# Tanh recurrence followed by three mixture-of-experts feed-forward layers with residual adds

A Trainium2 kernel in raw Bass, and a series of changes to it. Each change is traced through the code, then its result is given.

PE, ACT, DVE, Pool and SP each run their own instruction stream, and named semaphores order them. The streams first run a 32-step tanh recurrence, and DVE routes each quarter of the tokens by top-k and softmax once its steps are done. The first expert layer then runs 128 items, four 512-column chunks for each of 32 experts. Per item PE multiplies into one of banks 4 to 7, ACT applies Gelu, DVE applies the gate (the first expert has none), ACT and DVE split the result into a high and a low part, and PE accumulates three products into banks 0 to 3. This layer's activation buffers are rotating slots and its weight buffers alternate by expert parity, so each reuse rests on a counted wait.

## The inputs

The reference program's inputs, by name, type and shape:

~~~text
x: float32 [64, 32, 128]
cond_1024: float32 [64, 128]
L0_cond_Wx: float32 [128, 128]
L0_cond_Wh: float32 [128, 128]
L0_cond_b: float32 [128]
L0_ffn_ws1: float32 [128, 128]
L0_ffn_bs1: float32 [128]
L0_ffn_ws2: float32 [128, 128]
L0_ffn_bs2: float32 [128]
L0_ffn_We1: float32 [31, 128, 128]
L0_ffn_Be1: float32 [31, 128]
L0_ffn_We2: float32 [31, 128, 128]
L0_ffn_Be2: float32 [31, 128]
L0_ffn_Wr: float32 [128, 31]
L0_ffn_br: float32 [31]
L1_cond_gate_w: float32 [384, 4]
L1_cond_gate_b: float32 [4]
L1_cond_time_w: float32 [128, 8]
L1_cond_time_b: float32 [8]
L1_cond_ew1: float32 [4, 128, 512]
L1_cond_eb1: float32 [4, 512]
L1_cond_ew2: float32 [4, 512, 128]
L1_cond_eb2: float32 [4, 128]
L1_cond_sw1: float32 [128, 512]
L1_cond_sb1: float32 [512]
L1_cond_sw2: float32 [512, 128]
L1_cond_sb2: float32 [128]
L1_ffn_gate_w: float32 [8, 128]
L1_ffn_w1: float32 [8, 128, 512]
L1_ffn_b1: float32 [8, 512]
L1_ffn_w2: float32 [8, 512, 128]
L1_ffn_b2: float32 [8, 128]
~~~

## The kernel

This version passes the check below. Parts that the changes do not touch are left out, as marked.

~~~python
from contextlib import ExitStack
import concourse.bass as bass
from concourse import mybir
ACT = mybir.ActivationFunctionType
ALU = mybir.AluOpType
AX = mybir.AxisListType.X
F32 = mybir.dt.float32
F32R = mybir.dt.float32r
B, T, D = 64, 32, 128
NT = B * T
P = 128
TILES = NT // P
C0 = 512
J0 = NT // C0
C1 = 1024
J1 = NT // C1
E0, K0 = 31, 3
N0 = E0 + 1
EC, KC = 4, 2
NC_ = EC + 1
EF, KF = 8, 2
FC = 4
GW = 32
T_HEAD = T_WRIST = T // 3
NEG = -3.0e38
TAKEN = 3.0e38
R_B0 = 0
R_BC = R_B0 + N0
R_BF = R_BC + NC_ * FC
R_YC = R_BF + EF * FC
R_YF = R_YC + NC_
R_GF = R_YF + EF
ROWS = R_GF + EF
F0, F1 = ([("F", j, f) for f in range(FC)] for j in range(2))
SLOTS = {("c", True): F0 + [("A", 0, 0)] + F1 + [("X", 0, 0)],
         ("c", False): F0 + F1,
         ("f", True): F0[:2] + [("R", 0, 0)] + F0[2:] + F1[:2] + [("X", 0, 0)] + F1[2:],
         ("f", False): F0 + F1}
ALL = ((0, C1), (0, C1))
SEES = [ALL, ALL, ((0, T_HEAD * B), ((T_HEAD + T_WRIST) * B - C1, C1)), ((T_HEAD * B, C1), (0, C1)), ALL]
LAG0 = 4
N_SMALL = 15
N_WC = 3 + EC
N_WF = 1 + EF
LAG1 = 2
def build(nc, x, cond, Wx, Wh, rb, ws1, bs1, ws2, bs2, We1, Be1, We2, Be2, Wr, br,
          cgw, cgb, ctw, ctb, ew1, eb1, ew2, eb2, sw1, sb1, sw2, sb2, fgw, fw1, fb1, fw2, fb2, out):
    ctx = ExitStack()
    with ctx:
        def sb(name, shape, dt):
            return ctx.enter_context(nc.sbuf_tensor(name, shape, dt))
        def sem(name):
            return ctx.enter_context(nc.semaphore(name))
        nat = sb("nat", [P, TILES, D], F32)
        c_f = sb("c_f", [P, NT], F32)
        x_f = sb("x_f", [P, NT], F32)
# ... lines 57 to 60 left out
        raw2 = sb("raw2", [P, N0 * D], F32)
        rawc1 = sb("rawc1", [P, NC_ * FC * P], F32)
        rawc2 = sb("rawc2", [P, NC_ * FC * P], F32)
        w1h0 = sb("w1h0", [P, 2, D], F32R)
# ... lines 65 to 122 left out
        ps = ctx.enter_context(nc.psum_tensor("ps", [P, 8, 512], F32))
        bank = lambda n: ps[:, n, :]
        pair = lambda n: ps[:, n:n + 2, :].rearrange("p a b -> p (a b)")
        gt_d = nc.dram_tensor("gt_d", (GW, NT), F32, kind="Internal").ap()
        gf_d = nc.dram_tensor("gf_d", (EF, NT), F32, kind="Internal").ap()
# ... lines 128 to 185 left out
        s_lo = sem("s_lo")
        s_y = sem("s_y")
        s_yg = sem("s_yg")
        s_acc = sem("s_acc")
        s_agg = sem("s_agg")
        s_gc = sem("s_gc")
        s_c = sem("s_c")
        s_chi = sem("s_chi")
        s_clo = sem("s_clo")
        s_fin = sem("s_fin")
        s_outp = sem("s_outp")
        s_nat = sem("s_nat")
        SLOTS_C = sum(len(SLOTS["c", e == 0]) for e in range(NC_))
        ITEMS_C = NC_ * 2 * FC
        N_ITEMS0 = N0 * J0
        hid0, yg0 = (t[:].rearrange("p a (b c) -> p (a b) c", c=C0) for t in (hid, yg))
        hid_hi0, hid_lo0 = (t[:].rearrange("p a (b c) -> p (a b) c", c=C0) for t in (hid_hi, hid_lo))
        G0 = (h_f, gb)
        GC = h_f
        block = ctx.enter_context(nc.Block())
        x_v = x.rearrange("b (i s) d -> s b i d", s=2)
        out_v = out.rearrange("b (i s) d -> s b i d", s=2)
        def slot_base(phase, e):
            if isinstance(e, int) and e == 0:
                return 0 if phase == "c" else SLOTS_C
            usual, first = len(SLOTS[phase, False]), len(SLOTS[phase, True])
            return e * usual + ((0 if phase == "c" else SLOTS_C) + first - usual)
        def item_base(phase, e):
            return e * (2 * FC) + (0 if phase == "c" else ITEMS_C)
        def yg_base(phase, e):
            return e * 2 + (0 if phase == "c" else 2 * NC_)
        def experts(eng, count, body):
            body(0, True, False)
            with eng.Fori(1, count - 1) as e:
                body(e, False, False)
            body(count - 1, False, True)
        def last_of(phase, e):
            return ("c", NC_ - 1) if phase == "f" and isinstance(e, int) and e == 0 else (phase, e - 1)
        def sees(phase, e, j):
            return SEES[e][j] if phase == "c" else (0, C1)
        def acc_base(phase, e):
            return e * 2 + (0 if phase == "c" else 2 * (NC_ - 1))
        @block.sync
        def _(sp):
            def quarter(q):
                for s in range(2):
                    sp.dma_start(nat[64 * s:64 * s + 64, 4 * q:4 * q + 4, :],
                                 x_v[s, :, 4 * q:4 * q + 4, :]).then_inc(s_x[q], 16)
# ... lines 234 to 250 left out
            for dst, src in small:
                sp.dma_start(dst, src).then_inc(s_small, 16)
            for dst, routed, shared in ((raw1, We1, ws1), (raw2, We2, ws2)):
                d = dst[:].rearrange("p (e f) -> p e f", f=D)
# ... lines 255 to 263 left out
            for q in range(4):
# ... lines 265 to 267 left out
                sp.wait_ge(s_gd, 16 * (q + 1))
                sp.dma_start(G0[1][:, cut], gt_d[0:1, cut].broadcast_to([P, C0])).then_inc(s_g1[q], 16)
            def gates0_of(i, first):
                for par in range(2):
                    if not first:
                        sp.wait_ge(s_hg0, i * (2 * J0) + (par - 2) * J0)
                    elif par:
                        sp.wait_ge(s_hg0, J0)
                    else:
                        sp.wait_ge(s_inhi, 4)
# ... lines 278 to 280 left out
                    sp.dma_start(G0[par][:], gt_d[bass.ds(i * 2 + (par - 1), 1), :].broadcast_to([P, NT])
                                 ).then_inc(s_g0[par], 16)
            gates0_of(1, True)
            with sp.Fori(2, N0 // 2) as i:
                gates0_of(i, False)
            sp.wait_ge(s_w1lo0, N0)
            sp.wait_ge(s_w2lo0, N0)
            sp.dma_start(raw1[:].rearrange("p (e f) -> p e f", e=EF),
                         fw1.rearrange("e k f -> k e f")).then_inc(s_wf, 16)
            d = raw2[:].rearrange("p (e c f) -> p e c f", e=EF, c=FC)
            for e in range(EF):
                sp.dma_start(d[:, e, :, :], fw2[e].rearrange("(c p) f -> p c f", p=P)).then_inc(s_wf, 16)
            sp.wait_ge(s_free, SLOTS_C + SLOTS["f", True].index(("X", 0, 0)) + 1)
            gf_v = gf_d.rearrange("e (i t) -> i e t", t=P)
            for i in range(TILES):
                sp.dma_start(gf_v[i], gates_fT[i * EF:(i + 1) * EF, :]).then_inc(s_gd, 16)
            sp.wait_ge(s_gd, 16 * (4 + TILES))
            def gates_of(e, first):
                for j in range(J1):
                    if not first:
                        sp.wait_ge(s_yg, yg_base("f", e - 1) + (j + 1))
                    cut = slice(j * C1, (j + 1) * C1)
                    sp.dma_start(GC[:, cut], gf_d[bass.ds(e, 1), cut].broadcast_to([P, C1])).then_inc(s_gf[j], 16)
            gates_of(0, True)
            with sp.Fori(1, EF) as e:
# ... lines 306 to 313 left out
        def _(pool):
# ... lines 315 to 321 left out
            pool.wait_ge(s_const, 7)
            nc.gpsimd.memset(gates[:, :, E0:N0], 1.0).then_inc(s_const, 1)
            nc.gpsimd.memset(c_f[:], 0.0).then_inc(s_const, 1)
            def lo0(e, par, which):
                raw, hi, lo, s_hi, s_lo = ((raw1, w1h0, w1l0, s_w1hi0, s_w1lo0),
                                           (raw2, w2h0, w2l0, s_w2hi0, s_w2lo0))[which]
                pool.wait_ge(s_hi, e + 1)
                nc.gpsimd.tensor_tensor(lo[:, par, :], raw[:, bass.ds(e * D, D)], hi[:, par, :].bitcast(F32),
                                        ALU.subtract).then_inc(s_lo, 1)
            for q in range(4):
                cut = slice(q * C0, (q + 1) * C0)
                pool.wait_ge(s_inhi, q + 1)
                nc.gpsimd.tensor_tensor(in_lo[:, cut], h_f[:, cut], in_hi[:, cut].bitcast(F32),
                                        ALU.subtract).then_inc(s_inlo, 1)
                if q == 2:
                    lo0(0, 0, 0)
                    lo0(0, 0, 1)
            lo0(1, 1, 0)
            for q in range(4):
                cut = slice(q * C0, (q + 1) * C0)
                pool.wait_ge(s_h, T)
                nc.gpsimd.tensor_tensor(x_f[:, cut], x_f[:, cut], h_f[:, cut], ALU.add).then_inc(s_res, 1)
                if q == 1:
                    lo0(1, 1, 1)
            with pool.Fori(1, N0 // 2) as i:
                lo0(i * 2, 0, 0)
                lo0(i * 2, 0, 1)
                lo0(i * 2 + 1, 1, 0)
                lo0(i * 2 + 1, 1, 1)
            def w_lo(half, e, raws, count):
                hi, lo, raw = ((w1h, w1l, raws[0]), (w2h, w2l, raws[1]))[half // 2]
                at = half % 2 * 2 * P
                pool.wait_ge(s_wv, count)
                nc.gpsimd.tensor_tensor(lo[:, at:at + 2 * P], raw[:, bass.ds(e * (FC * P) + at, 2 * P)],
                                        hi[:, at:at + 2 * P].bitcast(F32), ALU.subtract).then_inc(s_wp, 1)
            def add(phase, e, j):
                acc = c_f if phase == "c" else x_f
                lo, hi = sees(phase, e, j)
                cut = slice(j * C1 + lo, j * C1 + hi)
                pool.wait_ge(s_yg, yg_base(phase, e) + j + 1)
                nc.gpsimd.tensor_tensor(acc[:, cut], acc[:, cut], yg[:, j, lo:hi], ALU.add).then_inc(s_acc, 1)
            for half in range(4):
                w_lo(half, 0, (rawc1, rawc2), half + 1)
# ... lines 365 to 386 left out
        def _(act):
            act.dma_start(wx[:], Wx).then_inc(s_rnnw, 16)
            act.dma_start(rb_c[:], rb.unsqueeze(1)).then_inc(s_rnnw, 16)
            act.wait_ge(s_cond, 2)
            nc.scalar.activation(silu_e[:], cond2[:], ACT.Exp, scale=-1.0).then_inc(s_silue, 1)
            def route_exp(q, cut, n, shifts):
                act.wait_ge(s_shift, shifts)
                nc.scalar.activation(ex[:, cut, 0:n], g_r1[:, cut, 0:n], ACT.Exp).then_inc(s_ex, 1)
            def w_hi0(par, cut, which):
                raw, hi, s = ((raw1, w1h0, s_w1hi0), (raw2, w2h0, s_w2hi0))[which]
                act.wait_ge(s_w0, 64)
                nc.scalar.activation(hi[:, par, :], raw[:, cut], ACT.Copy).then_inc(s, 1)
            act.wait_ge(s_rnnw, 64)
            for t in range(T):
                act.wait_ge(s_step, t + 1)
                nc.scalar.activation(h_f[:, t * B:(t + 1) * B], ps[:, t % 2, 0:B], ACT.Tanh,
                                     bias=rb_c[:, 0:1]).then_inc(s_h, 1)
                if t % 8 == 5 and t > 8:
                    q = t // 8 - 1
                    route_exp(q, slice(4 * q, 4 * q + 4), E0, q + 1)
                if t == T - 2:
                    w_hi0(0, slice(0, D), 0)
                    w_hi0(0, slice(0, D), 1)
            def item0(n, i, m, last):
                e_par, j = m // J0, m % J0
                act.wait_ge(s_z0, n + 1)
                if isinstance(n, int) and 4 <= n < J0 + 4:
                    act.wait_ge(s_lo0, n - 3)
                elif not (isinstance(n, int) and n < 4):
                    act.wait_ge(s_hg0, n - (J0 + 3))
                e = i * 2 + e_par
                if j == 0:
                    act.wait_ge(s_b0, e + 1)
                nc.scalar.activation(hid0[:, m % 4, :], bank(4 + m % 4), ACT.Gelu,
                                     bias=bias0_cur[:, e_par:e_par + 1]).then_inc(s_hid0, 1)
                if isinstance(n, int) and n == 0:
                    route_exp(3, slice(12, 16), E0, 4)
                if not (isinstance(n, int) and n == 0):
                    hi0(n - 1, (m - 1) % 8)
                if j == 0 and not (isinstance(n, int) and n == 0):
                    if not (isinstance(n, int) and n == J0):
                        act.wait_ge(s_y0, n - J0)
                    w_hi0(e_par, bass.ds(e * D, D), 1)
                if j == 0 and not (last and e_par == 1):
                    w_hi0(1 - e_par, bass.ds(e * D + D, D), 0)
            def hi0(n, m):
                if isinstance(n, int) and n < J0:
                    act.wait_ge(s_hid0, n + 1)
                    src = hid0
                else:
                    act.wait_ge(s_hg0, n - (J0 - 1))
                    src = yg0
                if not (isinstance(n, int) and n < 8):
                    act.wait_ge(s_y0, n - 7)
                nc.scalar.activation(hid_hi0[:, m % 8, :], src[:, m % 4, :], ACT.Copy).then_inc(s_hi0, 1)
            def pair0(i, first, last):
                for m in range(2 * J0):
                    item0(i * (2 * J0) + m, i, m, last)
            experts(act, N0 // 2, pair0)
            hi0(N_ITEMS0 - 1, 2 * J0 - 1)
            for q in range(4):
                cut = slice(q * C0, (q + 1) * C0)
                act.wait_ge(s_x1, q + 1)
                nc.scalar.activation(in_hi[:, cut], x_f[:, cut], ACT.Copy).then_inc(s_x1hi, 1)
            def c_hi(j):
                cut = slice(j * C1, (j + 1) * C1)
                act.wait_ge(s_c, j + 1)
                nc.scalar.activation(in_hi[:, cut], c_f[:, cut], ACT.Copy).then_inc(s_chi, 1)
            def body(phase):
                func = ACT.Gelu_apprx_tanh if phase == "c" else ACT.Relu
                def one(e, first, last):
                    n = 0
                    for k, (kind, j, f) in enumerate(SLOTS[phase, first]):
                        S = slot_base(phase, e) + k
                        lo, hi = sees(phase, e, j)
                        src = pair(4 + 2 * (k % 2))
                        act.wait_ge(s_full, S + 1)
                        if kind == "F":
                            item = item_base(phase, e) + n
                            bias = bias_cur[:, f:f + 1]
                            if j == 0 and f in (0, 2):
                                act.wait_ge(s_b, (e * 2 + (f // 2 + 1)) + (0 if phase == "c" else 2 * NC_))
                            if not (phase == "c" and first and n < 2):
                                act.wait_ge(s_lo, item - 1)
                            nc.scalar.activation(hid[:, n % 2, lo:hi], src[:, lo:hi], func,
                                                 bias=bias).then_inc(s_hid, 1)
                            if not (phase == "c" and first and n < 4):
                                act.wait_ge(s_y, item - 3)
                            nc.scalar.activation(hid_hi[:, n % 4, lo:hi], src[:, lo:hi], func,
                                                 bias=bias).then_inc(s_free, 1)
                            n += 1
                        elif kind == "A":
                            nc.scalar.activation(la[:], src[:, 0:EC], ACT.Copy).then_inc(s_free, 1)
                        elif kind == "R":
                            nc.scalar.activation(lgf[:, :, 0:EF],
                                                 src[:, 0:TILES * EF].rearrange("p (i e) -> p i e", e=EF),
                                                 ACT.Copy).then_inc(s_free, 1)
                        elif phase == "c":
                            nc.scalar.activation(gc_T[:].rearrange("p e b -> p (e b)"), src[:, 0:EC * B],
                                                 ACT.Copy).then_inc(s_free, 1)
                        else:
                            nc.scalar.activation(gates_fT[:], src[:, 0:P], ACT.Copy).then_inc(s_free, 1)
                        if phase == "c" and first and k == 6:
                            act.wait_ge(s_shift, 5)
                            nc.scalar.activation(ex[:, 0:1, 0:EC], g_r1[:, 0:1, 0:EC], ACT.Exp).then_inc(s_ex, 1)
                        if phase == "c" and last and k == 5:
# ... lines 493 to 495 left out
                        if phase == "f" and first and k == 5:
                            act.wait_ge(s_shift, 6)
                            nc.scalar.activation(ex[:, :, 0:EF], g_r1[:, :, 0:EF], ACT.Exp).then_inc(s_ex, 1)
                return one
# ... lines 500 to 502 left out
            for j in range(J1):
                act.wait_ge(s_outp, j + 1)
                nc.scalar.activation(nat[:, 8 * j:8 * j + 8, :], pair(4 + 2 * j).rearrange("p (i d) -> p i d", d=D),
                                     ACT.Copy).then_inc(s_nat, 1)
        @block.vector
        def _(dve):
            chain = [0]
            def link(ins):
                chain[0] += 1
                ins.then_inc(s_v, 1)
                dve.wait_ge(s_v, chain[0])
            V = nc.vector
# ... lines 515 to 517 left out
            for q in range(4):
                dve.wait_ge(s_xp, q + 1)
                V.tensor_copy(x_f[:, q * C0:(q + 1) * C0], bank(4 + q % 2)).then_inc(s_xt, 1)
            dve.wait_ge(s_silue, 1)
            link(V.tensor_scalar(silu_e[:], silu_e[:], 1.0, None, ALU.add))
            link(V.reciprocal(silu_e[:], silu_e[:]))
            V.tensor_tensor(silu2[:], cond2[:], silu_e[:], ALU.mult).then_inc(s_silu, 1)
            def biases_and_modulation():
                dve.wait_ge(s_rowp, 1)
                V.tensor_copy(cols[:], ps[:, 6, 128:128 + ROWS]).then_inc(s_cols, 1)
                dve.wait_ge(s_small, 16 * N_SMALL)
                dve.wait_ge(s_modp, 1)
                V.tensor_tensor(mod[:], ps[:, 6, 256:256 + 2 * EC], ctb_b[:], ALU.add).then_inc(s_mod, 1)
                dve.wait_ge(s_mod, 1)
                V.tensor_scalar(mod[:, 0:EC], mod[:, 0:EC], 1.0, None, ALU.add).then_inc(s_mod, 1)
            def topk(lg, tiles, n, k, take, part, pad):
                if part == 0:
# ... lines 535 to 545 left out
            def shift(lg, tiles, n):
                cut = slice(tiles[0], tiles[-1] + 1)
                link(V.tensor_tensor(taken[:, cut, 0:n], left[:, cut, 0:n], lg[:, cut, 0:n], ALU.not_equal))
                V.tensor_tensor(g_r1[:, cut, 0:n], lg[:, cut, 0:n],
                                top8[:, cut, 0:1].broadcast_to([P, len(tiles), n]),
                                ALU.subtract).then_inc(s_shift, 1)
            def softmax(tiles, n, exs, out_g):
                cut = slice(tiles[0], tiles[-1] + 1)
                dve.wait_ge(s_ex, exs)
                link(V.tensor_reduce(ssum[:, cut], ex[:, cut, 0:n], AX, ALU.add))
                link(V.reciprocal(rsum[:, cut], ssum[:, cut]))
                link(V.tensor_tensor(ex[:, cut, 0:n], ex[:, cut, 0:n], taken[:, cut, 0:n], ALU.mult))
                V.tensor_tensor(out_g, ex[:, cut, 0:n],
                                rsum[:, cut].unsqueeze(2).broadcast_to([P, len(tiles), n]),
                                ALU.mult).then_inc(s_gates, 1)
            def gates_T_out(q):
                dve.wait_ge(s_gTp, q + 1)
                V.tensor_copy(gates_T[:, q * C0:(q + 1) * C0], ps[0:GW, 7, :]).then_inc(s_gT, 1)
            def w_hi(half, e, raws):
                hi, raw = ((w1h, raws[0]), (w2h, raws[1]))[half // 2]
                at = half % 2 * 2 * P
                V.tensor_copy(hi[:, at:at + 2 * P], raw[:, bass.ds(e * (FC * P) + at, 2 * P)]).then_inc(s_wv, 1)
            def route0(q, part):
                tiles = list(range(4 * q, 4 * q + 4))
                if part == 0:
                    dve.wait_ge(s_lgp, q + 1)
                    V.tensor_tensor(lg0[:, 4 * q:4 * q + 4, 0:E0],
                                    ps[:, 2, 128 * q:128 * q + 128].rearrange("p (i e) -> p i e", e=GW)[:, :, 0:E0],
                                    br_b[:].unsqueeze(1).broadcast_to([P, 4, E0]), ALU.add).then_inc(s_lg, 1)
                    dve.wait_ge(s_lg, q + 1)
                    topk(lg0, tiles, E0, K0, take8, 0, 0)
                    topk(lg0, tiles, E0, K0, take8, 1, E0 + 9)
                    shift(lg0, tiles, E0)
                else:
                    softmax(tiles, E0, q + 1, gates[:, 4 * q:4 * q + 4, 0:E0])
            dve.wait_ge(s_const, 8)
            for q in range(4):
                dve.wait_ge(s_h, 8 * q + 8)
                cut = slice(q * C0, (q + 1) * C0)
                V.tensor_copy(in_hi[:, cut], h_f[:, cut]).then_inc(s_inhi, 1)
                route0(q, 0)
                if q < 3:
                    route0(q, 1)
                    gates_T_out(q)
                if q == 1:
                    biases_and_modulation()
                if q == 2:
                    dve.wait_ge(s_wc, 16 * N_WC)
                    for half in range(4):
                        w_hi(half, 0, (rawc1, rawc2))
            def bias0(e, par):
                V.tensor_scalar(bias0_cur[:, par:par + 1], cols[:, bass.ds(e + R_B0, 1)], 0.0, None,
                                ALU.add).then_inc(s_b0, 1)
            def bias1(phase, e, half):
                at = e * FC + ((R_BC if phase == "c" else R_BF) + 2 * half)
                V.tensor_scalar(bias_cur[:, 2 * half:2 * half + 2], cols[:, bass.ds(at, 2)], 0.0, None,
                                ALU.add).then_inc(s_b, 1)
            def hg0(n, i, m):
                j = m % J0
                dve.wait_ge(s_hid0, n + 1)
                if isinstance(n, int) and n < 2 * J0:
                    dve.wait_ge(s_g1[j], 16)
                elif j == 0:
                    dve.wait_ge(s_g0[m // J0], i * 16)
                if not (isinstance(n, int) and n < J0 + 4):
                    dve.wait_ge(s_lo0, n - 3)
                V.tensor_tensor(yg0[:, m % 4, :], hid0[:, m % 4, :], G0[m // J0][:, j * C0:(j + 1) * C0],
                                ALU.mult).then_inc(s_hg0, 1)
            def lo0(n, m):
                dve.wait_ge(s_hi0, n + 1)
                src = hid0 if isinstance(n, int) and n < J0 else yg0
                V.tensor_tensor(hid_lo0[:, m % 8, :], src[:, m % 4, :], hid_hi0[:, m % 8, :].bitcast(F32),
                                ALU.subtract).then_inc(s_lo0, 1)
            def pair0(i, first, last):
                for m in range(2 * J0):
                    n = i * (2 * J0) + m
                    if first and m == 6:
                        gates_T_out(3)
                    if not (first and m < J0):
                        hg0(n, i, m)
                    if not (first and m == 0):
                        lo0(n - 1, (m - 1) % 8)
                    if first and m == 1:
                        route0(3, 1)
                    if m % J0 == 0 and not (last and m == J0):
                        bias0(i * 2 + (m // J0 + 1), 1 - m // J0)
            bias0(0, 0)
            bias1("c", 0, 0)
            bias1("c", 0, 1)
            experts(dve, N0 // 2, pair0)
            lo0(N_ITEMS0 - 1, 2 * J0 - 1)
            def x1_lo(q):
                cut = slice(q * C0, (q + 1) * C0)
                dve.wait_ge(s_x1hi, q + 1)
                V.tensor_tensor(in_lo[:, cut], x_f[:, cut], in_hi[:, cut].bitcast(F32), ALU.subtract).then_inc(s_x1lo, 1)
            for q in range(4):
                cut = slice(q * C0, (q + 1) * C0)
                dve.wait_ge(s_res, q + 1)
                dve.wait_ge(s_y0, N_ITEMS0 - J0 + q + 1)
                V.tensor_tensor(x_f[:, cut], x_f[:, cut], bank(q), ALU.add).then_inc(s_x1, 1)
                if q:
                    x1_lo(q - 1)
            x1_lo(3)
            def means(part):
                seg = x_f[:].rearrange("p (t b) -> p b t", b=B)
                cuts = (slice(0, T_HEAD), slice(T_HEAD, T_HEAD + T_WRIST), slice(T_HEAD + T_WRIST, T))
                if part < 3:
                    if part == 0:
                        dve.wait_ge(s_x1, 4)
                    V.tensor_reduce(agg_s[:, part, :], seg[:, :, cuts[part]], AX, ALU.add).then_inc(s_v, 1)
                    chain[0] += 1
                    return
# ... lines 658 to 662 left out
                for k, count in enumerate((T, T - T_WRIST, T - T_HEAD)):
                    V.tensor_scalar(agg[:, k, :, :], agg_t[:, k, :].unsqueeze(1).broadcast_to([P, 2, B]),
                                    1.0 / count, None, ALU.mult).then_inc(s_agg, 1)
            def gate_c(part):
                if part == 0:
# ... lines 668 to 683 left out
            def route_f(part):
                tiles = list(range(TILES))
                if part == 0:
                    dve.wait_ge(s_free, SLOTS_C + 3)
                    topk(lgf, tiles, EF, KF, take8f, 0, 0)
                elif part == 1:
                    topk(lgf, tiles, EF, KF, take8f, 1, 16)
                    shift(lgf, tiles, EF)
                else:
                    softmax(tiles, EF, 6, gates_f[:])
            def evac(phase, e, j):
# ... lines 695 to 697 left out
                if phase == "c" and e == 0:
                    V.tensor_scalar(yg[:, j, lo:hi], pair(2 * j)[:, lo:hi], bias, None, ALU.add).then_inc(s_yg, 1)
                    return
                if phase == "f" and isinstance(e, int) and e == 0:
# ... lines 702 to 704 left out
                if phase == "c":
                    dve.wait_ge(s_free, len(SLOTS["c", True]))
                    n = (hi - lo) // B
                    V.scalar_tensor_tensor(yg[:, j, lo:hi].rearrange("p (t b) -> p t b", b=B),
                                           pair(2 * j)[:, lo:hi].rearrange("p (t b) -> p t b", b=B), bias,
                                           gc_T[:, e - 1, :].unsqueeze(1).broadcast_to([P, n, B]),
                                           ALU.add, ALU.mult).then_inc(s_yg, 1)
                    return
                dve.wait_ge(s_gf[j], e * 16 + 16)
                V.scalar_tensor_tensor(yg[:, j, :], pair(2 * j), bias, GC[:, j * C1:(j + 1) * C1],
                                       ALU.add, ALU.mult).then_inc(s_yg, 1)
            def total(phase, j):
                count = NC_ if phase == "c" else EF
                acc, s = (c_f, s_c) if phase == "c" else (x_f, s_fin)
                cut = slice(j * C1, (j + 1) * C1)
                dve.wait_ge(s_yg, yg_base(phase, count - 1) + j + 1)
                dve.wait_ge(s_acc, acc_base(phase, count - 1) + (j - 1))
                V.tensor_tensor(acc[:, cut], acc[:, cut], yg[:, j, :], ALU.add).then_inc(s, 1)
            def c_lo(j):
                cut = slice(j * C1, (j + 1) * C1)
                dve.wait_ge(s_chi, j + 1)
                V.tensor_tensor(in_lo[:, cut], c_f[:, cut], in_hi[:, cut].bitcast(F32), ALU.subtract).then_inc(s_clo, 1)
            def body(phase):
                raws = (rawc1, rawc2) if phase == "c" else (raw1, raw2)
                def one(e, first, last):
# ... lines 730 to 734 left out
                    for k, (kind, j, f) in enumerate(SLOTS[phase, first]):
# ... lines 736 to 739 left out
                        V.tensor_tensor(hid_lo[:, n % 4, lo:hi], hid[:, n % 2, lo:hi],
                                        hid_hi[:, n % 4, lo:hi].bitcast(F32), ALU.subtract).then_inc(s_lo, 1)
                        n += 1
                        if (j, f) == (0, 0) and not (phase == "c" and first):
# ... lines 744 to 791 left out
        def _(pe):
            M = nc.tensor
            def mm3(o, wts, src, start=True, stop=True):
                (wa, wb), (va, vb) = wts, src
                M.matmul(o, wa, va, start=start, stop=False, skip_group_check=True)
                M.matmul(o, wa, vb, start=False, stop=False, skip_group_check=True)
                return M.matmul(o, wb, va, start=False, stop=stop, skip_group_check=True)
            def x_tiles(q):
                pe.wait_ge(s_x[q], 32)
                if q >= 2:
                    pe.wait_ge(s_xt, q - 1)
                for k in range(4):
                    last = M.transpose(ps[:, 4 + q % 2, k * P:(k + 1) * P], nat[:, 4 * q + k, :], ident[:])
                last.then_inc(s_xp, 1)
# ... lines 806 to 809 left out
            def x_part(t):
                if t % 8 == 0:
                    pe.wait_ge(s_xt, t // 8 + 1)
                M.matmul(ps[:, t % 2, 0:B], wx[:], x_f[:, t * B:(t + 1) * B], start=True, stop=False)
            def logits(q):
                if q:
                    pe.wait_ge(s_lg, q)
                else:
                    pe.wait_ge(s_rt, 32)
                for i in range(4 * q, 4 * q + 4):
                    last = M.matmul(ps[:, 2, i * GW:i * GW + E0], h_f[:, i * P:(i + 1) * P], wr[:], start=True, stop=True)
                last.then_inc(s_lgp, 1)
            def gates_turn(q):
                pe.wait_ge(s_gates, q + 1)
                if q:
                    pe.wait_ge(s_gT, q)
                for k in range(4):
                    last = M.transpose(ps[0:GW, 7, k * P:(k + 1) * P], gates[:, 4 * q + k, :], ident[:])
                last.then_inc(s_gTp, 1)
            x_part(0)
            for t in range(T):
# ... lines 831 to 833 left out
                else:
                    pe.wait_ge(s_h, t)
                    prev = h_f[:, (t - 1) * B:t * B]
                M.matmul(ps[:, t % 2, 0:B], wh[:], prev, start=False, stop=True).then_inc(s_step, 1)
                if t + 1 < T:
                    x_part(t + 1)
# ... lines 840 to 844 left out
                if t == 19:
                    pe.wait_ge(s_silu, 1)
                    M.matmul(ps[:, 6, 256:256 + 2 * EC], silu2[:].rearrange("p a b -> p (a b)"), ctw_s[:],
                             start=True, stop=True).then_inc(s_modp, 1)
                if t % 8 == 0 and t:
                    logits(t // 8 - 1)
# ... lines 851 to 854 left out
            def item0(n, i, m, first):
                e_par, j = m // J0, m % J0
                cut = slice(j * C0, (j + 1) * C0)
                e = i * 2 + e_par
                if j == 0:
                    pe.wait_ge(s_w1lo0, e + 1)
                if first and e_par == 0:
                    pe.wait_ge(s_inlo, j + 1)
                if first and m == 2:
                    pe.wait_ge(s_mod, 1)
                if first and m == 3:
                    pe.wait_ge(s_gT, 3)
                if first and m == 2 * J0 - 1:
                    pe.wait_ge(s_gT, 4)
                if not (first and m < 4):
                    pe.wait_ge(s_hid0, n - 3)
                mm3(bank(4 + m % 4), (w1h0[:, e_par, :], w1l0[:, e_par, :]),
                    (in_hi[:, cut], in_lo[:, cut])).then_inc(s_z0, 1)
                if first and m == 5:
                    pe.wait_ge(s_hid0, 4)
                    gates_turn(3)
            def second0(n, m, e, first, last):
                e_par, j = m // J0, m % J0
                cut = slice(j * C0, (j + 1) * C0)
                if j == 0:
                    pe.wait_ge(s_w2lo0, e + 1)
                if first and m == 2:
                    pe.wait_ge(s_lg, 4)
                if last and e_par == 0:
                    M.matmul(bank(j), be2[:], gates_T[:, cut], start=False, stop=False, skip_group_check=True)
                pe.wait_ge(s_lo0, n + 1)
                mm3(bank(j), (w2h0[:, e_par, :], w2l0[:, e_par, :]),
                    (hid_hi0[:, m % 8, :], hid_lo0[:, m % 8, :]),
                    start=first and e_par == 0, stop=last and e_par == 1).then_inc(s_y0, 1)
            def pair0(i, first, last):
                for m in range(2 * J0):
                    item0(i * (2 * J0) + m, i, m, first)
                    if not (first and m < LAG0):
                        b = m - LAG0
                        second0(i * (2 * J0) + b, b % (2 * J0), i * 2 + b // J0, first and b >= 0, last and b >= 0)
            experts(pe, N0 // 2, pair0)
            for n in range(N_ITEMS0 - LAG0, N_ITEMS0):
                second0(n, n % (2 * J0), n // J0, False, True)
            def by_bank(lo, hi):
                return [(h, max(lo, 512 * h), min(hi, 512 * (h + 1))) for h in range(2)
                        if max(lo, 512 * h) < min(hi, 512 * (h + 1))]
            def second(phase, e, n, j, f):
                item = item_base(phase, e) + n
                wbase = 0 if phase == "c" else 4 * NC_
                if j == 0 and f in (0, 2):
                    pe.wait_ge(s_wp, e * 4 + (wbase + 3 + f // 2))
                if f == 0 and not (phase == "c" and e == 0):
                    pe.wait_ge(s_yg, yg_base(phase, e) + (j - 1))
                pe.wait_ge(s_lo, item + 1)
                cut = slice(f * P, (f + 1) * P)
                for h, lo, hi in by_bank(*sees(phase, e, j)):
                    last = mm3(bank(2 * j + h)[:, lo - 512 * h:hi - 512 * h], (w2h[:, cut], w2l[:, cut]),
                               (hid_hi[:, n % 4, lo:hi], hid_lo[:, n % 4, lo:hi]), start=f == 0, stop=f == FC - 1)
                last.then_inc(s_y, 1)
            def body(phase):
                def one(e, first, last):
# ... lines 916 to 922 left out
                    for k, (kind, j, f) in enumerate(slots):
                        S = slot_base(phase, e) + k
# ... lines 925 to 974 left out
_INS = ['x', 'cond_1024', 'L0_cond_Wx', 'L0_cond_Wh', 'L0_cond_b', 'L0_ffn_ws1', 'L0_ffn_bs1', 'L0_ffn_ws2',
# ... lines 976 to 979 left out
def kernel(**inputs):
# ... lines 981 to 986 left out
    for name in _INS:
        a = _np.ascontiguousarray(inputs[name])
        arrays[f"in_{name}_dram"] = a
        args.append(nc.dram_tensor(f"in_{name}_dram", a.shape, _mybir.dt.from_np(a.dtype), kind="ExternalInput").ap())
    args.append(nc.dram_tensor("out_0_dram", (B, T, D), F32, kind="ExternalOutput").ap())
# ... lines 992 to 995 left out
~~~

## The check

Each version is built for the chip and then run in the instruction-level simulator with its race detector on. The run must end, and the outputs must be finite and agree with the reference within bounds. A version can fail by a data race (a PSUM bank conflict among them), a semaphore race, a deadlock, NaN or inf, wrong values, a read of memory that it has not written, or a refusal by the build. The simulator fills memory that was never written with NaN and refuses most reads of bytes that still belong to an earlier tile.

## Change 1, to the kernel above

~~~diff
--- before.py
+++ after.py
@@ -336,7 +336,7 @@
                 if q == 2:
                     lo0(0, 0, 0)
                     lo0(0, 0, 1)
-            lo0(1, 1, 0)
+                    lo0(1, 1, 0)
             for q in range(4):
                 cut = slice(q * C0, (q + 1) * C0)
                 pool.wait_ge(s_h, T)
@@ -404,9 +404,12 @@
                 if t % 8 == 5 and t > 8:
                     q = t // 8 - 1
                     route_exp(q, slice(4 * q, 4 * q + 4), E0, q + 1)
-                if t == T - 2:
+                if t == T - 4:
                     w_hi0(0, slice(0, D), 0)
                     w_hi0(0, slice(0, D), 1)
+                if t == T - 3:
+                    w_hi0(1, slice(D, 2 * D), 0)
+            route_exp(3, slice(12, 16), E0, 4)
             def item0(n, i, m, last):
                 e_par, j = m // J0, m % J0
                 act.wait_ge(s_z0, n + 1)
@@ -419,15 +422,13 @@
                     act.wait_ge(s_b0, e + 1)
                 nc.scalar.activation(hid0[:, m % 4, :], bank(4 + m % 4), ACT.Gelu,
                                      bias=bias0_cur[:, e_par:e_par + 1]).then_inc(s_hid0, 1)
-                if isinstance(n, int) and n == 0:
-                    route_exp(3, slice(12, 16), E0, 4)
                 if not (isinstance(n, int) and n == 0):
                     hi0(n - 1, (m - 1) % 8)
                 if j == 0 and not (isinstance(n, int) and n == 0):
                     if not (isinstance(n, int) and n == J0):
                         act.wait_ge(s_y0, n - J0)
                     w_hi0(e_par, bass.ds(e * D, D), 1)
-                if j == 0 and not (last and e_par == 1):
+                if j == 0 and not (isinstance(n, int) and n == 0) and not (last and e_par == 1):
                     w_hi0(1 - e_par, bass.ds(e * D + D, D), 0)
             def hi0(n, m):
                 if isinstance(n, int) and n < J0:
@@ -578,6 +579,13 @@
                     shift(lg0, tiles, E0)
                 else:
                     softmax(tiles, E0, q + 1, gates[:, 4 * q:4 * q + 4, 0:E0])
+            def bias0(e, par):
+                V.tensor_scalar(bias0_cur[:, par:par + 1], cols[:, bass.ds(e + R_B0, 1)], 0.0, None,
+                                ALU.add).then_inc(s_b0, 1)
+            def bias1(phase, e, half):
+                at = e * FC + ((R_BC if phase == "c" else R_BF) + 2 * half)
+                V.tensor_scalar(bias_cur[:, 2 * half:2 * half + 2], cols[:, bass.ds(at, 2)], 0.0, None,
+                                ALU.add).then_inc(s_b, 1)
             dve.wait_ge(s_const, 8)
             for q in range(4):
                 dve.wait_ge(s_h, 8 * q + 8)
@@ -589,7 +597,11 @@
                     gates_T_out(q)
                 if q == 1:
                     biases_and_modulation()
-                if q == 2:
+                    dve.wait_ge(s_cols, 1)
+                    bias0(0, 0)
+                    bias0(1, 1)
+                    bias1("c", 0, 0)
+                    bias1("c", 0, 1)
                     dve.wait_ge(s_wc, 16 * N_WC)
                     for half in range(4):
                         w_hi(half, 0, (rawc1, rawc2))
@@ -627,11 +639,8 @@
                         lo0(n - 1, (m - 1) % 8)
                     if first and m == 1:
                         route0(3, 1)
-                    if m % J0 == 0 and not (last and m == J0):
+                    if m % J0 == 0 and not (first and m == 0) and not (last and m == J0):
                         bias0(i * 2 + (m // J0 + 1), 1 - m // J0)
-            bias0(0, 0)
-            bias1("c", 0, 0)
-            bias1("c", 0, 1)
             experts(dve, N0 // 2, pair0)
             lo0(N_ITEMS0 - 1, 2 * J0 - 1)
             def x1_lo(q):
~~~

Expert 1's first weight split and the last routing Exp move ahead of the expert loop, and the first bias copies and the `w_hi` copies move to `q == 1`. Two things are to be checked: whether `s_shift` can reach 4 before ACT issues any `item0`, and whether each count of `s_b0`, `s_w1hi0` and `s_w1lo0` still stands for the expert its waiter needs.

`shift` raises `s_shift` once in each `route0(q, 0)`, all four inside DVE's routing loop. The fourth needs `s_h` 32, from ACT's step loop, and `s_lgp` 4. PE's fourth `logits` stands ahead of its pair loop, because `second0` awaits `s_lg` 4 and no `logits` call lies between. DVE's earlier softmaxes need `s_ex` 1 to 3, from the Exps at t 13, 21 and 29. PE's pair loop calls only `gates_turn(3)`, so the turns that `gates_T_out` awaits in the routing loop come ahead of it. None of this needs a Gelu, so `s_shift` reaches 4.

`bias0` runs for experts 0 and 1 at `q == 1`, behind the `s_cols` wait. Pair 0 skips m 0 and adds expert 2 at m 4; a later pair i adds 2i + 1 and, unless it is the last, 2i + 2. Expert e stays increment e + 1. Expert 2 rewrites column 0 behind `hg0` of item 4, which waited for `s_hid0` 5.

ACT raises `s_w1hi0` for expert 0 after t 28 and expert 1 after t 29. Item 0 skips its copy, and item 4 adds expert 2. Pool's `lo0(1, 1, 0)` awaits count 2, given inside the step loop, and is the second increment of `s_w1lo0`, which PE's item 4 awaits.

Verdict: it passes the check.

Result: the version passed the check.

## Change 2, on top of change 1

This one passes the check and is taken as given; a later change starts from it.

~~~diff
--- before.py
+++ after.py
@@ -336,7 +336,7 @@
                 if q == 2:
                     lo0(0, 0, 0)
                     lo0(0, 0, 1)
-                    lo0(1, 1, 0)
+            lo0(1, 1, 0)
             for q in range(4):
                 cut = slice(q * C0, (q + 1) * C0)
                 pool.wait_ge(s_h, T)
@@ -605,13 +605,6 @@
                     dve.wait_ge(s_wc, 16 * N_WC)
                     for half in range(4):
                         w_hi(half, 0, (rawc1, rawc2))
-            def bias0(e, par):
-                V.tensor_scalar(bias0_cur[:, par:par + 1], cols[:, bass.ds(e + R_B0, 1)], 0.0, None,
-                                ALU.add).then_inc(s_b0, 1)
-            def bias1(phase, e, half):
-                at = e * FC + ((R_BC if phase == "c" else R_BF) + 2 * half)
-                V.tensor_scalar(bias_cur[:, 2 * half:2 * half + 2], cols[:, bass.ds(at, 2)], 0.0, None,
-                                ALU.add).then_inc(s_b, 1)
             def hg0(n, i, m):
                 j = m % J0
                 dve.wait_ge(s_hid0, n + 1)
~~~

## Change 3, on top of change 2

~~~diff
--- before.py
+++ after.py
@@ -336,7 +336,7 @@
                 if q == 2:
                     lo0(0, 0, 0)
                     lo0(0, 0, 1)
-            lo0(1, 1, 0)
+                    lo0(1, 1, 0)
             for q in range(4):
                 cut = slice(q * C0, (q + 1) * C0)
                 pool.wait_ge(s_h, T)
@@ -422,6 +422,8 @@
                     act.wait_ge(s_b0, e + 1)
                 nc.scalar.activation(hid0[:, m % 4, :], bank(4 + m % 4), ACT.Gelu,
                                      bias=bias0_cur[:, e_par:e_par + 1]).then_inc(s_hid0, 1)
+                if isinstance(n, int) and n == 0:
+                    route_exp(3, slice(12, 16), E0, 4)
                 if not (isinstance(n, int) and n == 0):
                     hi0(n - 1, (m - 1) % 8)
                 if j == 0 and not (isinstance(n, int) and n == 0):
~~~

Pool's `lo0(1, 1, 0)` moves back into the `q == 2` step, and `item0` issues `route_exp(3, ...)` after the first Gelu in addition to the call before the loop. Two things are to be checked: whether every write of `ex[:, 12:16, :]` is ordered against the `softmax` that reads and rescales it, and whether each `s_ex` count awaited stands for the Exp that its `softmax` needs.

The call ahead of `item0` and the new call inside it both write `ex[:, 12:16, 0:31]` on ACT. DVE issues the softmax for q 3 behind `lo0(0, 0)`, which waits for `s_hi0` 1. `hi0(0, 0)` stands behind both Exps on ACT's queue, which the Trainium skill's PSUM page calls strict FIFO, so the softmax follows both.

Between the two Exps stands Gelu 0, with waits for `s_z0` 1 and `s_b0` 1. The second Exp waits for `s_shift` 4, and that reaches back through DVE's `s_h` 32 to the last Tanh, ahead of the first Exp. No engine has yet waited for the first Exp's `s_ex` increment. No semaphore orders the second write of `ex` behind the first, which is a data race to the detector. Both store the same values, so this pair alone would not harm a chip.

`s_ex` gets a fifth increment in the first phase. Phase c's Exp becomes the sixth, so `softmax(tiles, EF, 6, gates_f[:])` no longer counts its own Exp. That second fault lies two layers later and is not reached.

Verdict: it fails with a data race.

Result: the version failed with a data race.

~~~text
RaceCondition: Single-core race (core 0)
WRITE(ex) without proper synchronization with prior op WRITE(ex) which is Activation instruction #42, but this WRITE is only synchronized with Activation instructions through #41.
Prior Instruction I-508 : ACT Activation wait:S[s_shift]>=4 out=[dt.float32@ex_set+384:[[512, 128], [32, 4], [1, 31]]] in=[dt.float32@g_r1_set+384:[[512, 128], [32, 4], [1, 31]], 0, 1, 0] func=ActivationFunctionType.Exp  update:S[s_ex]++1
Current Instruction I-513 : ACT Activation wait:S[s_shift]>=4 out=[dt.float32@ex_set+384:[[512, 128], [32, 4], [1, 31]]] in=[dt.float32@g_r1_set+384:[[512, 128], [32, 4], [1, 31]], 0, 1, 0] func=ActivationFunctionType.Exp  update:S[s_ex]++1
~~~

## Change 4, to the kernel above

~~~diff
--- before.py
+++ after.py
@@ -38,7 +38,7 @@
          ("f", False): F0 + F1}
 ALL = ((0, C1), (0, C1))
 SEES = [ALL, ALL, ((0, T_HEAD * B), ((T_HEAD + T_WRIST) * B - C1, C1)), ((T_HEAD * B, C1), (0, C1)), ALL]
-LAG0 = 4
+LAG0 = 3
 N_SMALL = 15
 N_WC = 3 + EC
 N_WF = 1 + EF
@@ -198,8 +198,6 @@
         SLOTS_C = sum(len(SLOTS["c", e == 0]) for e in range(NC_))
         ITEMS_C = NC_ * 2 * FC
         N_ITEMS0 = N0 * J0
-        hid0, yg0 = (t[:].rearrange("p a (b c) -> p (a b) c", c=C0) for t in (hid, yg))
-        hid_hi0, hid_lo0 = (t[:].rearrange("p a (b c) -> p (a b) c", c=C0) for t in (hid_hi, hid_lo))
         G0 = (h_f, gb)
         GC = h_f
         block = ctx.enter_context(nc.Block())
@@ -410,35 +408,33 @@
             def item0(n, i, m, last):
                 e_par, j = m // J0, m % J0
                 act.wait_ge(s_z0, n + 1)
-                if isinstance(n, int) and 4 <= n < J0 + 4:
-                    act.wait_ge(s_lo0, n - 3)
-                elif not (isinstance(n, int) and n < 4):
-                    act.wait_ge(s_hg0, n - (J0 + 3))
+                if isinstance(n, int) and 2 <= n < J0 + 2:
+                    act.wait_ge(s_lo0, n - 1)
+                elif not (isinstance(n, int) and n < 2):
+                    act.wait_ge(s_hg0, n - (J0 + 1))
                 e = i * 2 + e_par
                 if j == 0:
                     act.wait_ge(s_b0, e + 1)
-                nc.scalar.activation(hid0[:, m % 4, :], bank(4 + m % 4), ACT.Gelu,
+                nc.scalar.activation(hid[:, m % 2, 0:C0], bank(4 + m % 4), ACT.Gelu,
                                      bias=bias0_cur[:, e_par:e_par + 1]).then_inc(s_hid0, 1)
                 if isinstance(n, int) and n == 0:
                     route_exp(3, slice(12, 16), E0, 4)
                 if not (isinstance(n, int) and n == 0):
                     hi0(n - 1, (m - 1) % 8)
                 if j == 0 and not (isinstance(n, int) and n == 0):
-                    if not (isinstance(n, int) and n == J0):
-                        act.wait_ge(s_y0, n - J0)
                     w_hi0(e_par, bass.ds(e * D, D), 1)
                 if j == 0 and not (last and e_par == 1):
                     w_hi0(1 - e_par, bass.ds(e * D + D, D), 0)
             def hi0(n, m):
                 if isinstance(n, int) and n < J0:
                     act.wait_ge(s_hid0, n + 1)
-                    src = hid0
+                    src = hid
                 else:
                     act.wait_ge(s_hg0, n - (J0 - 1))
-                    src = yg0
-                if not (isinstance(n, int) and n < 8):
-                    act.wait_ge(s_y0, n - 7)
-                nc.scalar.activation(hid_hi0[:, m % 8, :], src[:, m % 4, :], ACT.Copy).then_inc(s_hi0, 1)
+                    src = yg
+                if not (isinstance(n, int) and n < 4):
+                    act.wait_ge(s_y0, n - 3)
+                nc.scalar.activation(hid_hi[:, m % 4, 0:C0], src[:, m % 2, 0:C0], ACT.Copy).then_inc(s_hi0, 1)
             def pair0(i, first, last):
                 for m in range(2 * J0):
                     item0(i * (2 * J0) + m, i, m, last)
@@ -607,14 +603,13 @@
                     dve.wait_ge(s_g1[j], 16)
                 elif j == 0:
                     dve.wait_ge(s_g0[m // J0], i * 16)
-                if not (isinstance(n, int) and n < J0 + 4):
-                    dve.wait_ge(s_lo0, n - 3)
-                V.tensor_tensor(yg0[:, m % 4, :], hid0[:, m % 4, :], G0[m // J0][:, j * C0:(j + 1) * C0],
+                dve.wait_ge(s_lo0, n - 1)
+                V.tensor_tensor(yg[:, m % 2, 0:C0], hid[:, m % 2, 0:C0], G0[m // J0][:, j * C0:(j + 1) * C0],
                                 ALU.mult).then_inc(s_hg0, 1)
             def lo0(n, m):
                 dve.wait_ge(s_hi0, n + 1)
-                src = hid0 if isinstance(n, int) and n < J0 else yg0
-                V.tensor_tensor(hid_lo0[:, m % 8, :], src[:, m % 4, :], hid_hi0[:, m % 8, :].bitcast(F32),
+                src = hid if isinstance(n, int) and n < J0 else yg
+                V.tensor_tensor(hid_lo[:, m % 4, 0:C0], src[:, m % 2, 0:C0], hid_hi[:, m % 4, 0:C0].bitcast(F32),
                                 ALU.subtract).then_inc(s_lo0, 1)
             def pair0(i, first, last):
                 for m in range(2 * J0):
@@ -873,28 +868,29 @@
                 if first and m == 5:
                     pe.wait_ge(s_hid0, 4)
                     gates_turn(3)
-            def second0(n, m, e, first, last):
+            def second0(n, m, first, last):
                 e_par, j = m // J0, m % J0
                 cut = slice(j * C0, (j + 1) * C0)
-                if j == 0:
-                    pe.wait_ge(s_w2lo0, e + 1)
                 if first and m == 2:
                     pe.wait_ge(s_lg, 4)
                 if last and e_par == 0:
                     M.matmul(bank(j), be2[:], gates_T[:, cut], start=False, stop=False, skip_group_check=True)
                 pe.wait_ge(s_lo0, n + 1)
                 mm3(bank(j), (w2h0[:, e_par, :], w2l0[:, e_par, :]),
-                    (hid_hi0[:, m % 8, :], hid_lo0[:, m % 8, :]),
+                    (hid_hi[:, m % 4, 0:C0], hid_lo[:, m % 4, 0:C0]),
                     start=first and e_par == 0, stop=last and e_par == 1).then_inc(s_y0, 1)
             def pair0(i, first, last):
                 for m in range(2 * J0):
                     item0(i * (2 * J0) + m, i, m, first)
                     if not (first and m < LAG0):
                         b = m - LAG0
-                        second0(i * (2 * J0) + b, b % (2 * J0), i * 2 + b // J0, first and b >= 0, last and b >= 0)
+                        w = b % (2 * J0)
+                        if w % J0 == 0:
+                            pe.wait_ge(s_w2lo0, i * 2 + (w // J0 + 1))
+                        second0(i * (2 * J0) + b, w, first and b >= 0, last and b >= 0)
             experts(pe, N0 // 2, pair0)
             for n in range(N_ITEMS0 - LAG0, N_ITEMS0):
-                second0(n, n % (2 * J0), n // J0, False, True)
+                second0(n, n % (2 * J0), False, True)
             def by_bank(lo, hi):
                 return [(h, max(lo, 512 * h), min(hi, 512 * (h + 1))) for h in range(2)
                         if max(lo, 512 * h) < min(hi, 512 * (h + 1))]
~~~

The first phase now uses two half-slots of `hid` and `yg` and four of `hid_hi` and `hid_lo`, with `LAG0` at 3 and some waits moved or dropped. Two things are to be checked: whether the new `s_lo0`, `s_hg0` and `s_y0` counts cover every slot's last read, and whether `w2h0` is overwritten only after the last `second0` that reads its old weights.

Gelu n now reuses the half-slot of item n - 2. Items 0 to 3 are read from `hid` by `hi0` and `lo0`; Gelus 2 to 5 wait for `s_lo0` n - 1, which is `lo0` of n - 2, itself behind `hi0`. Later items are read from `hid` only by `hg0`, and `s_hg0` n - 5 is its increment for n - 2. `hg0` reuses `yg` after `s_lo0` n - 1. `hi0` of n waits for `s_y0` n - 3, so `second0` of n - 4 has read both halves, and `lo0` of n - 4 came before it. After item n, PE awaits `lo0` of n - 3, which needs Gelus only through n - 2, and each Gelu's own wait needs only earlier ACT work, so nothing circles.

At `j == 0`, `hi0(n - 1, ...)` runs just ahead of `w_hi0` and waits for `s_y0` n - 4. That covers item n - 5, the last of expert e - 2, the slot's former owner. Expert 1 finds its slot fresh. PE's `s_w2lo0` wait falls at m 3 and m 7 with counts 2i + 1 and 2i + 2; m 0 to 2 give w 5 to 7 and need none.

Verdict: it passes the check.

Result: the version passed the check.

## Change 5, to the kernel above

~~~diff
--- before.py
+++ after.py
@@ -410,10 +410,10 @@
             def item0(n, i, m, last):
                 e_par, j = m // J0, m % J0
                 act.wait_ge(s_z0, n + 1)
-                if isinstance(n, int) and 4 <= n < J0 + 4:
-                    act.wait_ge(s_lo0, n - 3)
-                elif not (isinstance(n, int) and n < 4):
-                    act.wait_ge(s_hg0, n - (J0 + 3))
+                if isinstance(n, int) and 2 <= n < J0 + 2:
+                    act.wait_ge(s_lo0, n - 1)
+                elif not (isinstance(n, int) and n < 2):
+                    act.wait_ge(s_hg0, n - (J0 + 1))
                 e = i * 2 + e_par
                 if j == 0:
                     act.wait_ge(s_b0, e + 1)
~~~

The waits before the Gelu in ACT's `item0` ask for `s_lo0` and `s_hg0` counts two higher, and the switch between them comes two items earlier. Two things are to be checked: whether every awaited count can be reached without the Gelu that waits for it, and whether the last reads of each `hid0` slot are covered on both sides of the switch.

For n 2 to 5, `s_lo0` n - 1 is raised by `lo0` of n - 2. It needs `hi0` of n - 2, which ACT issues in `item0` of n - 1, ahead of Gelu n. At n 5, `hg0` of item 4 also stands ahead of it on DVE and needs `s_hid0` 5 and the first gate quarter, copied out by `gates_T_out(0)` during routing. From n 6, `s_hg0` n - 5 is `hg0` of n - 2. That needs Gelu n - 2 and earlier DVE steps, which need `hi0` only through n - 4. The printed waits of SP's gate loads from expert 2 on are for `s_inhi` 4 or for `s_hg0` of earlier items. Ahead of `hg0` of item 6, `gates_T_out(3)` needs `gates_turn(3)`, which follows PE's item 5 and waits for `s_hid0` 4. No count needs the Gelu that awaits it.

`hid0` has four slots, so Gelu n overwrites item n - 4. Gelus 4 and 5 need `s_lo0` 1 and 2 and get 3 and 4. Gelus 6 and 7 overwrite items 2 and 3, read by `hi0` and `lo0`; ACT already passed `s_lo0` 4 at n 5, and `lo0` of 3 followed `hi0` of 3. From n 8 the need is `s_hg0` n - 7, and n - 5 exceeds it.

Verdict: it passes the check.

Result: the version passed the check.
